# A change to a kernel

A Trainium2 kernel in raw Bass. Each change is traced through the code before it is run; then its result is given, and at the end why.

## The inputs

The reference program's inputs, by name, type and shape:

~~~text
x: float32 [16, 512, 64, 64]
L0_conv_K_w: float32 [49, 512]
L0_conv_K_b: float32 [49]
L0_conv_conv0_w: float32 [512, 512]
L0_conv_conv0_b: float32 [512]
L0_conv_ln_w: float32 [512, 7, 7]
L0_conv_ln_b: float32 [512, 7, 7]
L0_conv_conv1_w: float32 [512, 512]
L0_conv_conv1_b: float32 [512]
L1_conv_weights1: float32 [64, 64, 64, 64]
L1_conv_weights2: float32 [64, 64, 64, 64]
~~~

## The kernel

This version passes the check below. Parts that the changes do not touch are left out, as marked.

~~~python
import numpy as np
from contextlib import ExitStack
import concourse.bass as bass
from concourse import mybir
from concourse.alu_op_type import AluOpType as ALU
F32 = mybir.dt.float32
ACT = mybir.ActivationFunctionType
AX = mybir.AxisListType
P = 128
B, C, H, W = 16, 512, 64, 64
HW = H * W
K = 7
TAPS = K * K
PAD = K // 2
T = C // P
GN_EPS = 1e-5
LN_EPS = 1e-5
GN_CH = 16
EROWS = 8
KBLK = H // EROWS + 1
WP = W + 2 * PAD
ERUN = KBLK * WP
XCH = EROWS * ERUN
COPIES = 4
LOADED = 2
QCH = P // (COPIES * EROWS)
QUADS = P // (QCH * EROWS)
SLOTS = QCH * QUADS
G = C // SLOTS
JQ = 2
BAND = 3 * EROWS - 1
BROW = COPIES * BAND * JQ
WIN = 2 * EROWS * JQ
XR = 4
WR = 4
GH = G // 2
TK = 64
HALF = HW // 2
NB = 512
PE_AT = {0: ["mean"], 1: ["var"], 3: ["logit_bias", "logits0"], 4: ["logits1", "logits2"],
# ... lines 41 to 44 left out
DVE_AT = {0: ["group_mean"], 1: ["group_var"], 2: ["group_rstd"], 3: ["logit_bias", "logits0"],
# ... lines 46 to 50 left out
STATS_AT = 24
XP_AT = {1 + 2 * u: u for u in range(2 * T)}
EXP_AT = 7
ROOT_AT, LN_ROOT_AT = 1, 21
BORDER_AT = {4 + 2 * u: u for u in range(2 * T)}
IMAGE_AT = 18
BAND_AT = 25
BANDS_IN = 27
AHEAD = 2
EXPAND_AHEAD = 3
ETURN_AT = [9, 11, 13, 15]
def layer0(nc, x_in, y_out, xpad, band, kw_t, k_b, c0_t, c0_b, c1_t, c1_b, ln_w, ln_b, consts, batches):
    with ExitStack() as ctx:
        def sb(name, shape):
            return ctx.enter_context(nc.sbuf_tensor(name, shape, F32))
        def sem(name):
            return ctx.enter_context(nc.semaphore(name))
# ... lines 68 to 117 left out
        def bank(name):
            return ctx.enter_context(nc.psum_tensor(name, [P, NB], F32))
# ... lines 120 to 144 left out
        passed = sem("passed")
# ... lines 146 to 171 left out
        NCONST = 16 * 17
        RIMS = 7
        block = ctx.enter_context(nc.Block())
        def over_batches(eng, body, peeled=1):
            body(None)
            if batches > peeled:
                with eng.Fori(0, batches - peeled) as b:
                    body(b)
            for b in range(max(batches - peeled, 0), batches):
                body(b)
        def plan(b):
            if b is None:
                return False, 0
            if isinstance(b, int) and b == batches - 1:
                return True, None
            return True, b + 1
        @block.sync
        def _(sp):
            for dst, src in ((kw, kw_t), (kb2, k_b), (c0, c0_t), (c1, c1_t), (c0b, c0_b), (c1b, c1_b),
                             (lnw, ln_w), (lnb, ln_b), (ident, consts["ident"]), (group_avg, consts["group_avg"]),
                             (all_avg, consts["all_avg"]), (peer, consts["peer"]), (both, consts["both"]),
                             (fold, consts["fold"]), (slot_sel, consts["slot_sel"]), (step_mask, consts["step_mask"]),
                             (ch_mask, consts["ch_mask"])):
                sp.dma_start(dst[:], src).then_inc(consts_in, 16)
            sp.wait_ge(xs_clear, 1)
            def load_bands(b, h):
                if not (isinstance(b, int) and b == 0):
                    sp.wait_ge(expanded, b * (2 * G) - 2 * G + 2 * GH * (h + 1) + 2)
                    sp.sem_inc(sp_passed, 1)
                sp.wait_ge(band_stored, b * (16 * T) + 16 * T)
                sp.sem_inc(sp_passed, 1)
                for j in range(COPIES):
                    for ch in range(QCH):
                        off = (GH * h * SLOTS + ch) * BROW + j * BAND * JQ
                        row = band[b, off:off + WIN]
                        src = bass.AP(row.tensor, row.offset, [[JQ, EROWS], [QCH * BROW, GH * QUADS], [1, WIN]])
                        p0 = (j * QCH + ch) * EROWS
                        sp.dma_start(bands[p0:p0 + EROWS, GH * QUADS * h:GH * QUADS * (h + 1), :], src
                                     ).then_inc(bands_in[h], 16)
            def load_step(b, g):
                sp.wait_ge(step_done, b * G + g + 1)
                img = xpad[b, g * SLOTS * XCH:(g + 1) * SLOTS * XCH].rearrange("(q p w) -> p q w", q=QUADS, w=ERUN)
                for j in range(LOADED):
                    sp.dma_start(xs[32 * j:32 * j + 32, g % XR, :, 0:ERUN - j], img[:, :, j:ERUN]).then_inc(xs_in[g % XR], 16)
            def store_steps(b, g):
                sp.wait_ge(evacuated, b * G + g + 1 + 2)
                sp.sem_inc(sp_passed, 1)
                s = (g // 2) % 2
                img = y_out[b].rearrange("(s g) (k e) w -> e s g k w", g=G, e=EROWS)
                for e in range(EROWS):
                    sp.dma_start(img[e, :, g - 1:g + 1], stage[e::EROWS, s].rearrange("p g (k w) -> p g k w", w=W)
                                 ).then_inc(stored[s], 16)
            def first_steps(b, g):
                if g == 0:
                    for half in range(2):
                        sp.wait_ge(xp_stored[half], b * (16 * T) + 16 * T)
                load_step(b, g)
            def batch(b, last):
                for g in range(G):
                    if g + XR < G:
                        load_step(b, g + XR)
                    elif not last:
                        first_steps(b + 1, g + XR - G)
                    if g == 2:
                        load_bands(b, 1)
                    if g == BANDS_IN and not last:
                        load_bands(b + 1, 0)
                    if g % 2:
                        store_steps(b, g)
            load_bands(0, 0)
            for g in range(XR):
                first_steps(0, g)
            with sp.Fori(0, batches - 1) as b:
                batch(b, False)
            batch(batches - 1, True)
# ... lines 247 to 250 left out
            def load_image(b, u):
                t, part = u // 2, slice(HALF * (u % 2), HALF * (u % 2) + HALF)
                pool.dma_start(xt[:, t, part], x_in[b, t * P:(t + 1) * P].rearrange("c h w -> c (h w)")[:, part]
                               ).then_inc(x_in_s[t], 16)
# ... lines 255 to 295 left out
            def body(b):
                conv, a = plan(b)
                for g in range(G):
                    if conv and g + EXPAND_AHEAD < G:
                        expand(b, g + EXPAND_AHEAD)
                    elif a is not None and g + EXPAND_AHEAD >= G:
                        expand(a, g + EXPAND_AHEAD - G)
                    if a is not None:
                        prep_at(a, g)
# ... lines 305 to 311 left out
        def _(act):
            act.wait_ge(consts_in, NCONST)
            act.sem_inc(evacuated, 2)
            for s in range(2):
                act.sem_inc(stored[s], 16)
            def pad_copy(b, u):
                t, half = divmod(u, 2)
                act.wait_ge(x_in_s[t], b * 32 + 32)
                if u >= 2 or not (isinstance(b, int) and b == 0):
                    act.wait_ge(xp_stored[half], b * (16 * T) + 16 * t)
                src = xt[:, t, :].rearrange("p (k h w) -> p h k w", h=EROWS, w=W)
                for lo, hi, k in ((0, 4, 0),) if half == 0 else ((4, EROWS - PAD, 0), (EROWS - PAD, EROWS, 1)):
                    rows = src[:, 0:EROWS - PAD] if k == 0 else src[:, EROWS - PAD:EROWS]
                    rows = rows[:, ::-1][:, lo - (EROWS - PAD) * k:hi - (EROWS - PAD) * k]
                    ins = nc.scalar.copy(xp[:, lo:hi, k:k + KBLK - 1, PAD:PAD + W], rows)
                ins.then_inc(x_padded, 1)
            def evacuate(b, g):
                s = (g // 2) % 2
                act.wait_ge(step_done, b * G + g + 1 + XR)
                if g == 0:
                    act.wait_ge(pe_step["cbias"], b + 1)
                    act.wait_ge(evacuated, b * G + 2)
                    nc.scalar.copy(cbias[:], bias_ps[:, 0:G]).then_inc(cbias_set, 1)
                    act.wait_ge(cbias_set, b + 1)
                if g % 2 == 0:
                    act.wait_ge(stored[s], b * (16 * EROWS * G // 4) + 16 * EROWS * (g // 4) + 16)
                nc.scalar.activation(stage[:, s, g % 2, :], conv_ps[g % 2][:], ACT.Identity,
                                     bias=cbias[:, g:g + 1]).then_inc(evacuated, 1)
            def prep_at(b, g):
                if g in XP_AT:
                    pad_copy(b, XP_AT[g])
                if g == ROOT_AT:
                    act.wait_ge(s_var, b + 1)
                    nc.scalar.activation(root[:], var[:], ACT.Sqrt).then_inc(act_root, 1)
                if g == EXP_AT:
                    act.wait_ge(s_nzmax, b + 1)
                    nc.scalar.activation(z[:], z[:], ACT.Exp, bias=nzmax[:, 0:1], accum_out=esum[:, 0:1]).then_inc(act_exp, 1)
                if g in ETURN_AT:
                    r = ETURN_AT.index(g)
                    act.wait_ge(pe_step["eturn"], 4 * b + r + 1)
                    if r >= 2:
                        act.wait_ge(pe_step["taps"], b * 16 + 4 * (r - 1))
                    nc.scalar.copy(e_t[:, r % 2, :], eturn_ps[:]).then_inc(act_eturn, 1)
                if g == LN_ROOT_AT:
                    act.wait_ge(s_lnvar, b + 1)
                    nc.scalar.activation(ln_s[:, 3:4], ln_s[:, 2:3], ACT.Sqrt).then_inc(act_root, 1)
            def body(b):
                conv, a = plan(b)
                for g in range(G):
                    if conv:
                        evacuate(b, g)
                    if a is not None:
                        prep_at(a, g)
            over_batches(act, body)
            for s in range(2):
                act.wait_ge(stored[s], batches * 16 * EROWS * G // 4 + 16)
        @block.vector
        def _(dve):
# ... lines 370 to 374 left out
            def done(ins):
                ins.then_inc(dve_step, 1)
                n[0] += 1
            def settle():
                dve.wait_ge(dve_step, base[0] + n[0])
            def shift(b, g):
                half = LOADED * QCH * EROWS
                dve.wait_ge(xs_in[g % XR], b * (16 * LOADED * G // XR) + 16 * LOADED * (g // XR + 1))
                v.tensor_copy(xs[half:2 * half, g % XR, :, 0:ERUN - LOADED], xs[0:half, g % XR, :, LOADED:ERUN]
                              ).then_inc(shifted, 1)
            def stats_of(b, i):
                t, k = divmod(i, HW // NB)
                if k == 0:
                    dve.wait_ge(x_in_s[t], b * 32 + 32)
                done(v.bn_stats(stats[:, t, k, :], xt[:, t, k * NB:(k + 1) * NB]))
            def stats_end(b):
                settle()
                dve.sem_inc(passed, 1)
                for t in range(T):
                    done(v.bn_aggr(mv[:, t, :], stats[:, t].rearrange("p i s -> p (i s)")))
                settle()
                dve.sem_inc(s_stat, 1)
            def group_mean(b):
                dve.wait_ge(pe_step["mean"], b + 1)
                dve.wait_ge(pads_set, RIMS * T * b + 1)
                done(v.tensor_copy(mean[:], mean_ps))
                settle()
                done(v.tensor_tensor(dev[:], mv[:, :, 0], mean[:], ALU.subtract))
                settle()
                done(v.tensor_tensor(dev[:], dev[:], dev[:], ALU.mult))
                settle()
                v.tensor_tensor(dev[:], dev[:], mv[:, :, 1], ALU.add).then_inc(s_dev, 1)
            def group_var(b):
                dve.wait_ge(pe_step["var"], b + 1)
                v.tensor_scalar(var[:], var_ps, GN_EPS, None, ALU.add).then_inc(s_var, 1)
# ... lines 410 to 426 left out
            def logit_bias(b):
                dve.wait_ge(pe_step["zbias"], b + 1)
                done(v.tensor_tensor(zbias[:], kb2[:], zb_ps, ALU.subtract))
                settle()
            def logits(b, i):
                dve.wait_ge(pe_step["logits"], 4 * b + i + 1)
                v.tensor_scalar(z[:, i * NB:(i + 1) * NB], turn_ps[i % 2][:], zbias[:, 0:1], None, ALU.add).then_inc(s_z, 1)
            def logit_max(b):
                dve.wait_ge(s_z, 4 * b + 4)
                v.tensor_reduce(zmax[:], z[:], AX.X, ALU.max).then_inc(s_zmax, 1)
            def peer_max(b):
                dve.wait_ge(pe_step["peer"], b + 1)
                done(v.tensor_tensor(nzmax[:], zmax[:], peer_ps, ALU.max))
                settle()
                v.tensor_scalar(nzmax[:], nzmax[:], -1.0, None, ALU.mult).then_inc(s_nzmax, 1)
            def total(b):
                dve.wait_ge(pe_step["total"], b + 1)
                v.reciprocal(rsum[:], tot_ps).then_inc(s_rsum, 1)
            def turned(b, k):
                for i in (2 * k, 2 * k + 1):
                    dve.wait_ge(pe_step["xturn"], 32 * b + i + 1)
                    if k:
                        dve.wait_ge(pe_step["taps"], 16 * b + k)
                    v.tensor_copy(x_t[:, i % 2, :], turn_ps[i % 2][:]).then_inc(s_xt, 1)
            def normalise(b):
                dve.wait_ge(pe_step["taps"], 16 * b + 16)
                dve.wait_ge(s_rsum, b + 1)
                v.tensor_scalar(taps_n[:], taps_ps[:], rsum[:, 0:1], None, ALU.mult).then_inc(s_tapsn, 1)
            def taps(b):
                dve.wait_ge(pe_step["fold"], b + 1)
                for t in range(T):
                    done(v.tensor_scalar(fil[:, t, :], fil_ps[:, t, :], mean[:, t:t + 1], rstd[:, t:t + 1],
                                         ALU.subtract, ALU.mult))
                settle()
                dve.sem_inc(s_fil, 1)
            def conv0(b):
                dve.wait_ge(pe_step["conv0"], b + 1)
                done(v.tensor_tensor(fil0[:], fil2_ps, c0b[:].unsqueeze(2).broadcast_to([P, T, TAPS]), ALU.add))
                settle()
                done(v.bn_stats(fstat[:], fil0[:].rearrange("p t k -> p (t k)")))
                settle()
                dve.sem_inc(passed, 1)
                v.bn_aggr(fmv[:], fstat[:]).then_inc(s_fmv, 1)
            def ln_mean(b):
                dve.wait_ge(pe_step["lnm"], b + 1)
                done(v.tensor_copy(ln_s[:, 0:1], lnm_ps))
                settle()
                done(v.tensor_tensor(ln_s[:, 1:2], fmv[:, 0:1], ln_s[:, 0:1], ALU.subtract))
                settle()
                done(v.tensor_tensor(ln_s[:, 1:2], ln_s[:, 1:2], ln_s[:, 1:2], ALU.mult))
                settle()
                v.tensor_tensor(ln_s[:, 1:2], ln_s[:, 1:2], fmv[:, 1:2], ALU.add).then_inc(s_lndev, 1)
            def ln_var(b):
                dve.wait_ge(pe_step["lnv"], b + 1)
                v.tensor_scalar(ln_s[:, 2:3], lnv_ps, LN_EPS, None, ALU.add).then_inc(s_lnvar, 1)
# ... lines 482 to 533 left out
            def body(b):
                conv, a = plan(b)
                if a is None:
                    more = False
                else:
                    more = not (isinstance(a, int) and a == batches - 1)
                    n[0], base[0] = 0, a * DVE_STEPS + chunks + T
                for g in range(G):
                    if conv and g + AHEAD < G:
                        shift(b, g + AHEAD)
                    elif a is not None and g + AHEAD >= G:
                        shift(a, g + AHEAD - G)
                    if a is not None:
                        for name in DVE_AT.get(g, ()):
                            pieces[name](a)
                    if more and g >= STATS_AT:
                        for i in range(per_step):
                            stats_of(a + 1, per_step * (g - STATS_AT) + i)
                        if g == G - 1:
                            stats_end(a + 1)
                if more:
                    assert n[0] == DVE_STEPS, n
# ... lines 556 to 560 left out
        def _(pe):
# ... lines 562 to 564 left out
            def conv_step(b, g, s):
# ... lines 566 to 576 left out
                if s == 1:
                    ins.then_inc(step_done, 1)
            def mean_(b):
                pe.wait_ge(s_stat, b + 1)
                mm(mean_ps, group_avg[:], mv[:, :, 0], start=True, stop=True).then_inc(pe_step["mean"], 1)
            def var_(b):
                pe.wait_ge(s_dev, b + 1)
                mm(var_ps, group_avg[:], dev[:], start=True, stop=True).then_inc(pe_step["var"], 1)
            def logit_bias(b):
                pe.wait_ge(s_kws, b + 1)
                for h in range(2):
                    for t in range(T):
                        ins = mm(zb_ps[TK * h:TK * h + TK], kws[:, t, :], mean[:, t:t + 1], start=t == 0, stop=t == T - 1)
                ins.then_inc(pe_step["zbias"], 1)
# ... lines 591 to 600 left out
            def peer_max(b):
                pe.wait_ge(s_zmax, b + 1)
                mm(peer_ps, peer[:], zmax[:], start=True, stop=True).then_inc(pe_step["peer"], 1)
            def total(b):
                pe.wait_ge(act_exp, b + 1)
                mm(tot_ps, both[:], esum[:], start=True, stop=True).then_inc(pe_step["total"], 1)
# ... lines 607 to 634 left out
            def taps(b):
                pe.wait_ge(s_tapsn, b + 1)
                for t in range(T):
                    ins = mm(fil_ps[:, t, :], taps_n[:, t * P:(t + 1) * P], fold[:], start=t == 0, stop=t == T - 1,
                             skip_group_check=True)
                ins.then_inc(pe_step["fold"], 1)
            def dense(b, weights, src, dst, ready, signal):
                pe.wait_ge(ready, b + 1)
                for o in range(T):
                    for t in range(T):
                        ins = mm(dst[:, o, :], weights[:, t, o * P:(o + 1) * P], src[:, t, :], start=t == 0, stop=t == T - 1)
                ins.then_inc(signal, 1)
            def ln_mean(b):
                pe.wait_ge(s_fmv, b + 1)
                mm(lnm_ps, all_avg[:], fmv[:, 0:1], start=True, stop=True).then_inc(pe_step["lnm"], 1)
            def ln_var(b):
                pe.wait_ge(s_lndev, b + 1)
                mm(lnv_ps, all_avg[:], ln_s[:, 1:2], start=True, stop=True).then_inc(pe_step["lnv"], 1)
            def bias_fold(b):
                pe.wait_ge(s_fmask, b + 1)
                if not (isinstance(b, int) and b == 0):
                    pe.wait_ge(cbias_set, b)
                for t in range(T):
                    ins = mm(bias_ps[:, 0:G], slot_sel[:, t, :], fmask[:, t, :], start=t == 0, stop=t == T - 1)
                ins.then_inc(pe_step["cbias"], 1)
# ... lines 660 to 667 left out
            def body(b):
                conv, a = plan(b)
                for g in range(G):
                    work = PE_AT.get(g, ()) if a is not None else ()
                    if conv:
                        conv_step(b, g, 0)
                    for name in work[:-1]:
                        steps[name](a)
                    if conv:
                        conv_step(b, g, 1)
                    for name in work[-1:]:
                        steps[name](a)
            over_batches(pe, body)
DVE_STEPS = 84
# ... lines 682 to 698 left out
    def taps(a):
        return a.reshape(*a.shape[:-1], K, K)[..., ::-1, :].reshape(a.shape)
    def rows(a):
        return np.ascontiguousarray(a.reshape(T, P, -1).transpose(1, 0, 2))
# ... lines 703 to 709 left out
FCH = 64
HALFK = H // 2 + 1
SGRP = FCH // GN_CH
RI = 2
SPEC = W * RI
KQ = 16
def forward(nc, y_out, spec, consts, batches):
    with ExitStack() as ctx:
        def sb(name, shape):
            return ctx.enter_context(nc.sbuf_tensor(name, shape, F32))
        def sem(name):
            return ctx.enter_context(nc.semaphore(name))
        img = sb("img", [P, 2, FCH, W])
        zh = sb("zh", [P, 2, 2, FCH, HALFK])
        xh = sb("xh", [P, 2, HALFK, SPEC])
        half_avg = sb("half_avg", [P, P])
        fh = sb("fh", [P, RI, 2 * HALFK])
        fw = sb("fw", [P, SPEC])
        st = sb("st", [P, SGRP, 2, 6])
        mv = sb("mv1", [P, SGRP, 2])
# ... lines 730 to 735 left out
        h_ps = [ctx.enter_context(nc.psum_tensor(f"h_ps{i}", [P, NB], F32)) for i in range(2)]
        w_ps = [ctx.enter_context(nc.psum_tensor(f"w_ps{i}", [P, NB], F32)) for i in range(2)]
        s_ps = ctx.enter_context(nc.psum_tensor("s_ps", [P, NB], F32))
# ... lines 739 to 744 left out
        zh_done = sem("zh_done")
        w_done = sem("w_done")
        xh_done = sem("xh_done")
        spec_out = sem("spec_out")
        spec_free = sem("spec_free")
        dve_step = sem("f_dve_step")
        passed = sem("f_passed")
        NH = FCH // 4
        NW = HALFK // 3
        STEPS = 20
        block = ctx.enter_context(nc.Block())
        def pairs(eng, body):
            with eng.Fori(0, batches // 2) as i:
                for k in range(2):
                    body(2 * i + k, k, 2 * i)
        @block.sync
        def _(sp):
            for dst, src in ((half_avg, consts["half_avg"]), (fh, consts["fh"]), (fw, consts["fw"])):
                sp.dma_start(dst[:], src).then_inc(consts_in, 16)
            def body(b, k, b0):
                sp.wait_ge(img_used, b + 1)
                for blk in range(2):
                    lo = blk * (C - FCH)
                    sp.dma_start(img[FCH * blk:FCH * (blk + 1), k], y_out[b, lo:lo + FCH].rearrange("c h w -> h c w")
                                 ).then_inc(img_in[k], 16)
            pairs(sp, body)
        @block.gpsimd
        def _(pool):
            def body(b, k, b0):
                pool.wait_ge(xh_done, b * NW + NW + 2)
                pool.dma_start(spec[:, :, b, :].rearrange("k c s -> c k s"), xh[:, k]).then_inc(spec_out, 16)
                pool.wait_ge(spec_out, b * 16 + 16)
                pool.sem_inc(spec_free, 1)
            pairs(pool, body)
        @block.vector
        def _(dve):
            v = nc.vector
            counts = []
            def body(b, k, b0):
                n = [0]
                def done(ins):
                    ins.then_inc(dve_step, 1)
                    n[0] += 1
                def settle():
                    dve.wait_ge(dve_step, b * STEPS + n[0])
                dve.wait_ge(img_in[k], b0 * 16 + 32)
                flat = img[:, k].rearrange("p c w -> p (c w)")
                size = GN_CH * W
                for g in range(SGRP):
                    for i in range(2):
                        done(v.bn_stats(st[:, g, i, :], flat[:, size * g + NB * i:size * g + NB * (i + 1)]))
                settle()
                dve.sem_inc(passed, 1)
                for g in range(SGRP):
                    done(v.bn_aggr(mv[:, g, :], st[:, g].rearrange("p i s -> p (i s)")))
                settle()
                dve.sem_inc(s_stat, 1)
                dve.wait_ge(pe_mean, b + 1)
                done(v.tensor_copy(mean[:], s_ps[:, 0:SGRP]))
                settle()
                done(v.tensor_tensor(dev[:], mv[:, :, 0], mean[:], ALU.subtract))
                settle()
                done(v.tensor_tensor(dev[:], dev[:], dev[:], ALU.mult))
                settle()
                v.tensor_tensor(dev[:], dev[:], mv[:, :, 1], ALU.add).then_inc(s_dev, 1)
                dve.wait_ge(pe_var, b + 1)
                v.tensor_scalar(var[:], s_ps[:, SGRP:2 * SGRP], GN_EPS, None, ALU.add).then_inc(s_var, 1)
                dve.wait_ge(s_root, b + 1)
                dve.wait_ge(s_norm, b * SGRP + 1)
                done(v.reciprocal(rstd[:], root[:]))
                settle()
                done(v.tensor_tensor(newt[:], rstd[:], rstd[:], ALU.mult))
                dve.wait_ge(s_var, b + 1)
                settle()
                done(v.tensor_tensor(newt[:], newt[:], var[:], ALU.mult))
                settle()
                done(v.tensor_scalar(newt[:], newt[:], -0.5, 1.5, ALU.mult, ALU.add))
                settle()
                v.tensor_tensor(rstd[:], rstd[:], newt[:], ALU.mult).then_inc(dve_step, 1)
                n[0] += 1
                settle()
                for g in range(SGRP):
                    part = flat[:, size * g:size * (g + 1)]
                    v.tensor_scalar(part, part, mean[:, g:g + 1], rstd[:, g:g + 1], ALU.subtract, ALU.mult).then_inc(s_norm, 1)
                counts.append(n[0])
                for i in range(NW):
                    dve.wait_ge(w_done, b * NW + i + 2)
                    if i == 0:
                        dve.wait_ge(spec_free, b + 1)
                    v.tensor_copy(xh[:, k, 3 * i:3 * i + 3, :].rearrange("p k s -> p (k s)"), w_ps[(k * NW + i) % 2][:, 0:3 * SPEC]
                                  ).then_inc(xh_done, 1)
            dve.sem_inc(xh_done, 2)
            dve.sem_inc(s_norm, 1)
            dve.sem_inc(spec_free, 2)
            pairs(dve, body)
            assert counts[0] == STEPS, counts
        @block.scalar
        def _(act):
            act.sem_inc(zh_done, 2)
            def body(b, k, b0):
                act.wait_ge(s_var, b + 1)
                nc.scalar.activation(root[:], var[:], ACT.Sqrt).then_inc(s_root, 1)
                for i in range(NH):
                    act.wait_ge(h_done, b * NH + i + 1)
                    if i == 0:
                        act.wait_ge(w_done, b0 * NW + 1)
                    src = h_ps[i % 2][:, 0:4 * 2 * HALFK].rearrange("p (c g k) -> p c g k", c=4, g=2)
                    nc.scalar.copy(zh[:, k, :, 4 * i:4 * i + 4, :].rearrange("p g c k -> p c g k"), src).then_inc(zh_done, 1)
            pairs(act, body)
        @block.tensor
        def _(pe):
            mm = nc.tensor.matmul
            pe.wait_ge(consts_in, 48)
            pe.sem_inc(img_used, 2)
            def body(b, k, b0):
                pe.wait_ge(s_stat, b + 1)
                mm(s_ps[:, 0:SGRP], half_avg[:], mv[:, :, 0], start=True, stop=True).then_inc(pe_mean, 1)
                pe.wait_ge(s_dev, b + 1)
                mm(s_ps[:, SGRP:2 * SGRP], half_avg[:], dev[:], start=True, stop=True).then_inc(pe_var, 1)
                pe.wait_ge(s_norm, b * SGRP + SGRP + 1)
                for i in range(NH):
                    pe.wait_ge(zh_done, b * NH + i + 1)
                    for c in range(4):
                        for r in range(RI):
                            ins = mm(h_ps[i % 2][FCH * r:FCH * r + FCH, 2 * HALFK * c:2 * HALFK * (c + 1)],
                                     img[:, k, 4 * i + c, :], fh[:, r, :], start=True, stop=True)
                    ins.then_inc(h_done, 1)
                pe.wait_ge(h_done, b * NH + NH)
                pe.sem_inc(img_used, 1)
                pe.wait_ge(zh_done, b * NH + NH + 2)
                for i in range(NW):
                    pe.wait_ge(xh_done, b * NW + i + 1)
                    for j in range(3):
                        lhs = zh[:, k].rearrange("p g c k -> p (g c) k")[:, :, 3 * i + j]
                        ins = mm(w_ps[(k * NW + i) % 2][:, SPEC * j:SPEC * (j + 1)], lhs, fw[:], start=True, stop=True)
                    ins.then_inc(w_done, 1)
            pe.sem_inc(w_done, 1)
            pairs(pe, body)
def mix(nc, w1, w2, spec, mixed, cols, consts, batches):
    with ExitStack() as ctx:
        def sb(name, shape):
            return ctx.enter_context(nc.sbuf_tensor(name, shape, F32))
        def sem(name):
            return ctx.enter_context(nc.semaphore(name))
        rows_a = sb("rows_a", [P, 2, FCH, 2 * W])
        rows_b = sb("rows_b", [P, 2, FCH, 2 * W])
        even = sb("even", [P, 2, KQ, 2 * FCH])
        xk = sb("xk", [P, 2, batches, W, RI])
        xr = sb("xr", [P, 2, W, RI, batches])
        yk = sb("yk", [P, W // 4, P])
        yt = sb("yt", [P, batches * P])
        zt = sb("zt", [P, batches * P])
        gw = sb("gw", [P, P])
        m_ps = [ctx.enter_context(nc.psum_tensor(f"m_ps{i}", [P, NB], F32)) for i in range(2)]
        c_ps = [ctx.enter_context(nc.psum_tensor(f"c_ps{i}", [P, NB], F32)) for i in range(2)]
        consts_in = sem("m_consts_in")
        cleared = sem("m_cleared")
        w_in = [sem("w_in0"), sem("w_in1")]
        w0_in = sem("w0_in")
        xk_in = [sem("xk_in0"), sem("xk_in1")]
        turned = sem("m_turned")
        even_parts = sem("even_parts")
        even_done = sem("even_done")
        mixed_done = sem("mixed_done")
        y_copied = sem("y_copied")
        y_out = sem("y_out")
        yt_in = sem("yt_in")
        passed = sem("m_passed")
        c_done = sem("c_done")
        c_copied = sem("c_copied")
        z_out = sem("z_out")
        NC = batches * P // NB
        RB = RI * batches
        block = ctx.enter_context(nc.Block())
        def frequencies(eng, body):
            body(0, 0, 1, True)
            with eng.Fori(0, HALFK // 4) as i:
                for j in range(4):
                    body(4 * i + 1 + j, (1 + j) % 2, j // 2, j % 2 == 0)
        @block.sync
        def _(sp):
            sp.dma_start(gw[:], consts["gw"]).then_inc(consts_in, 16)
            for blk, w in ((0, w1), (1, w2)):
                sp.dma_start(rows_a[FCH * blk:FCH * (blk + 1), 1, :, 0:W], w[:, :, 0, :]).then_inc(w0_in, 16)
            def load_rows(kx, ring):
                for blk, w in ((0, w1), (1, w2)):
                    part = slice(FCH * blk, FCH * (blk + 1))
                    sp.dma_start(rows_a[part, ring].rearrange("p o (r w) -> p o r w", r=2), w[:, :, bass.ds(kx, 2), :]
                                 ).then_inc(w_in[ring], 16)
                    sp.dma_start(rows_b[part, ring].rearrange("p o (r w) -> p o r w", r=2), w[:, :, bass.ds(H - 1 - kx, 2), :]
                                 ).then_inc(w_in[ring], 16)
            def load_spec(kx, par):
                sp.dma_start(xk[:, par], spec[kx].rearrange("c b (k r) -> c b k r", r=RI)).then_inc(xk_in[par], 16)
            def load_mixed(kx):
                sp.dma_start(yt[:], mixed[kx].rearrange("s b c -> s (b c)")).then_inc(yt_in, 16)
            load_spec(0, 0)
            load_rows(1, 0)
            load_spec(1, 1)
            with sp.Fori(0, HALFK // 4 - 1) as i:
                for j in range(4):
                    kx = 4 * i + 1 + j
                    if j % 2 == 0:
                        sp.wait_ge(even_done, 4 * kx)
                        load_rows(kx + 2, 1 - j // 2)
                    sp.wait_ge(turned, kx)
                    load_spec(kx + 1, j % 2)
                    sp.wait_ge(y_out, kx * 128)
                    sp.sem_inc(passed, 1)
                    sp.wait_ge(c_done, kx * NC)
                    load_mixed(kx - 1)
            for kx in range(HALFK - 4, HALFK + 1):
                if kx == HALFK - 4:
                    sp.wait_ge(even_done, 4 * kx)
                    load_rows(kx + 2, 1)
                if kx + 1 < HALFK:
                    sp.wait_ge(turned, kx)
                    load_spec(kx + 1, (kx + 1) % 2)
                sp.wait_ge(y_out, kx * 128)
                sp.sem_inc(passed, 1)
                sp.wait_ge(c_done, kx * NC)
                load_mixed(kx - 1)
        @block.vector
        def _(dve):
            v = nc.vector
            v.memset(even[:], 0.0).then_inc(cleared, 1)
            dve.wait_ge(cleared, 1)
            def body(kx, par, ring, first):
                a_row, b_row = (0, 1) if first else (1, 0)
                a, bb = rows_a[:, ring], rows_b[:, ring]
                if isinstance(kx, int):
                    dve.wait_ge(w0_in, 32)
                    bb, b_row = a, 0
                elif first:
                    dve.wait_ge(w_in[ring], 16 * (kx - 1 - 2 * ring) + 64)
                a = a[:, :, W * a_row:W * (a_row + 1)]
                bb = bb[:, :, W * b_row:W * (b_row + 1)]
                for i in range(W // KQ):
                    dve.wait_ge(mixed_done, 4 * kx + i + 3)
                    for blk in range(2):
                        part = slice(FCH * blk, FCH * (blk + 1))
                        out = even[part, i % 2, :, FCH * blk:FCH * (blk + 1)].rearrange("p k o -> p o k")
                        top = W - KQ * i
                        if i == 0:
                            v.tensor_tensor(out[:, :, 0:1], a[part, :, 0:1], bb[part, :, 0:1], ALU.add).then_inc(even_parts, 1)
                            v.tensor_tensor(out[:, :, 1:KQ], a[part, :, 1:KQ], bb[part, :, W - KQ + 1:W][:, :, ::-1], ALU.add
                                            ).then_inc(even_parts, 1)
                        else:
                            v.tensor_tensor(out, a[part, :, KQ * i:KQ * (i + 1)], bb[part, :, top - KQ + 1:top + 1][:, :, ::-1],
                                            ALU.add).then_inc(even_parts, 1)
                    dve.wait_ge(even_parts, 10 * kx + 2 * i + 4)
                    dve.sem_inc(even_done, 1)
            frequencies(dve, body)
        @block.scalar
        def _(act):
            act.sem_inc(y_copied, 2)
            act.sem_inc(c_copied, 2)
            def turn(kx, par):
                act.wait_ge(xk_in[par], (kx - par) * 8 + 16)
                act.wait_ge(mixed_done, 4 * kx)
                nc.scalar.copy(xr[:, par], xk[:, par].rearrange("p b k r -> p k r b")).then_inc(turned, 1)
            def mix_out(kx):
                for i in range(4):
                    act.wait_ge(mixed_done, 4 * kx + i + 1 + 4)
                    if i == 0:
                        act.wait_ge(y_out, kx * 128)
                    nc.scalar.copy(yk[:, 4 * i:4 * i + 4].rearrange("p s c -> p (s c)"), m_ps[i % 2][:]
                                   ).then_inc(y_copied, 1)
                act.wait_ge(y_copied, 4 * kx + 4 + 2)
                dst = mixed[kx].rearrange("(s q r) b c -> q r b s c", q=4, r=RI)
                for q in range(4):
                    for r in range(RI):
                        p0 = q * 32 + r * batches
                        act.dma_start(dst[q, r], yk[p0:p0 + batches]).then_inc(y_out, 16)
            def inverse_out(kx):
                for i in range(NC):
                    act.wait_ge(c_done, kx * NC + i + 1 + NC)
                    if i == 0:
                        act.wait_ge(z_out, kx * 32)
                    nc.scalar.copy(zt[:, NB * i:NB * (i + 1)], c_ps[i % 2][:]).then_inc(c_copied, 1)
                act.wait_ge(c_copied, kx * NC + NC + 2)
                dst = cols.rearrange("w r b c -> w r (b c)")
                act.dma_start(dst[:, kx, :], zt[0:W]).then_inc(z_out, 16)
                im = H + (kx > 0) if isinstance(kx, int) and kx in (0, HALFK - 1) else H // 2 + kx
                act.dma_start(dst[:, im, :], zt[W:2 * W]).then_inc(z_out, 16)
            turn(0, 0)
            mix_out(0)
            turn(1, 1)
            mix_out(1)
            inverse_out(0)
            with act.Fori(1, HALFK // 2 - 1) as i:
                for j in range(2):
                    turn(2 * i + j, j)
                    mix_out(2 * i + j)
                    inverse_out(2 * i + j - 1)
            for kx in range(HALFK - 3, HALFK):
                turn(kx, kx % 2)
                mix_out(kx)
                inverse_out(kx - 1)
            inverse_out(HALFK - 1)
            act.wait_ge(z_out, HALFK * 32)
        @block.tensor
        def _(pe):
            mm = nc.tensor.matmul
            pe.wait_ge(consts_in, 16)
            pe.wait_ge(cleared, 1)
            pe.sem_inc(mixed_done, 4)
            pe.sem_inc(c_done, NC)
            def products(kx, par):
                pe.wait_ge(turned, kx + 1)
                for i in range(4):
                    pe.wait_ge(even_done, 4 * kx + i + 1)
                    pe.wait_ge(y_copied, 4 * kx + i + 1)
                    for s in range(4):
                        for q in range(4):
                            kw = 16 * i + 4 * s + q
                            lhs = xr[:, par, kw].rearrange("p r b -> p (r b)")
                            ins = mm(m_ps[i % 2][32 * q:32 * q + RB, P * s:P * (s + 1)], lhs, even[:, i % 2, kw % KQ, :],
                                     start=True, stop=True)
                    ins.then_inc(mixed_done, 1)
            def inverse(kx):
                pe.wait_ge(yt_in, 16 * kx + 16)
                for i in range(NC):
                    pe.wait_ge(c_copied, kx * NC + i + 1)
                    mm(c_ps[i % 2][:], gw[:], yt[:, NB * i:NB * (i + 1)], start=True, stop=True).then_inc(c_done, 1)
            products(0, 0)
            with pe.Fori(0, HALFK // 2) as i:
                for j in range(2):
                    products(2 * i + 1 + j, 1 - j)
                    inverse(2 * i + j)
            inverse(HALFK - 1)
def backward(nc, y_out, cols, consts, batches):
    with ExitStack() as ctx:
        def sb(name, shape):
            return ctx.enter_context(nc.sbuf_tensor(name, shape, F32))
        def sem(name):
            return ctx.enter_context(nc.semaphore(name))
        zb = sb("zb", [P, 2, W // 2, P])
        xb = sb("xb", [P, 2, HW])
        gh = sb("gh", [P, P])
        ps = [ctx.enter_context(nc.psum_tensor(f"d_ps{i}", [P, NB], F32)) for i in range(4)]
# ... lines 1085 to 1090 left out
        ND = W // 2 // 4
        block = ctx.enter_context(nc.Block())
        def pairs(eng, body):
            with eng.Fori(0, batches // 2) as i:
                for k in range(2):
                    body(2 * i + k, k, 2 * i)
        @block.sync
        def _(sp):
            sp.dma_start(gh[:], consts["gh"]).then_inc(consts_in, 16)
            for k in range(2):
                sp.sem_inc(outs[k], 16)
            def body(b, k, b0):
                src = cols[:, 0:H, b, :].rearrange("(u v) r c -> v r u c", v=2)
                for v in range(2):
                    if v == 0:
                        sp.wait_ge(added, b * ND - ND + 4 + 2 * ND)
                    sp.dma_start(zb[H * v:H * (v + 1), k], src[v]).then_inc(zb_in[k], 16)
                sp.wait_ge(outs[k], b0 * 16 + 16)
                for blk in range(2):
                    lo = blk * (C - FCH)
                    sp.dma_start(xb[FCH * blk:FCH * (blk + 1), k], y_out[b, lo:lo + FCH].rearrange("c h w -> c (h w)")
                                 ).then_inc(xb_in[k], 16)
            pairs(sp, body)
        @block.tensor
        def _(pe):
            pe.wait_ge(consts_in, 16)
            def body(b, k, b0):
                pe.wait_ge(zb_in[k], b0 * 16 + 32)
                for i in range(ND):
                    pe.wait_ge(added, b * ND + i + 1 + 2 * ND)
                    for j in range(4):
                        ins = nc.tensor.matmul(ps[i % 4][:, P * j:P * (j + 1)], zb[:, k, 4 * i + j, :], gh[:], start=True, stop=True)
                    ins.then_inc(d_done, 1)
            pairs(pe, body)
        @block.vector
        def _(dve):
            dve.sem_inc(added, 4 + 2 * ND)
            def body(b, k, b0):
                dve.wait_ge(xb_in[k], b0 * 16 + 32)
                img = xb[:, k].rearrange("p (h w) -> p w h", w=W)
                for i in range(ND):
                    dve.wait_ge(d_done, b * ND + i + 1)
                    cols_ = img[:, 8 * i:8 * i + 8, :]
                    nc.vector.tensor_tensor(cols_, ps[i % 4][:].rearrange("p (w h) -> p w h", w=8), cols_, ALU.add).then_inc(added, 1)
            pairs(dve, body)
        @block.scalar
        def _(act):
            def body(b, k, b0):
                act.wait_ge(added, b * ND + ND + 4 + 2 * ND)
                for blk in range(2):
                    lo = blk * (C - FCH)
                    act.dma_start(y_out[b, lo:lo + FCH].rearrange("c h w -> c (h w)"), xb[FCH * blk:FCH * (blk + 1), k]
                                  ).then_inc(outs[k], 16)
            pairs(act, body)
            for k in range(2):
                act.wait_ge(outs[k], 16 * batches + 16)
def layer1_constants():
    f = np.float32
    n = np.arange(H)
    turn = (n[:, None] * n[None]) % H
    cos, sin = np.cos(2 * np.pi * turn / H), np.sin(2 * np.pi * turn / H)
    cos[turn == H // 4] = cos[turn == 3 * H // 4] = 0
    sin[turn == H // 2] = 0
    fh = np.zeros((2, H, RI, 2, HALFK))
    for g in range(2):
        fh[g, :, 0, g], fh[g, :, 1, g] = cos[:, :HALFK], -sin[:, :HALFK]
    fw = np.zeros((RI, W, W, RI))
    fw[0, :, :, 0], fw[1, :, :, 0], fw[0, :, :, 1], fw[1, :, :, 1] = cos, sin, -sin, cos
# ... lines 1159 to 1172 left out
def build(nc, ap, out, consts):
    def scratch(name, shape):
        return nc.dram_tensor(name, shape, F32).ap()
# ... lines 1176 to 1183 left out
_OUT = ((B, C, H, W), "float32")
def kernel(x, L0_conv_K_w, L0_conv_K_b, L0_conv_conv0_w, L0_conv_conv0_b, L0_conv_ln_w, L0_conv_ln_b,
# ... lines 1186 to 1196 left out
    ap = {n[3:]: nc.dram_tensor(n, a.shape, F32, kind="ExternalInput").ap() for n, a in arrays.items()}
    out = nc.dram_tensor("out", _OUT[0], F32, kind="ExternalOutput").ap()
# ... lines 1199 to 1202 left out
~~~

## The check

Each version is built for the chip and then run in the instruction-level simulator with its race detector on. The run must end, and the outputs must be finite and agree with the reference within bounds. A version can fail by a data race, a semaphore race, a deadlock, NaN or inf, wrong values, a read of memory that it has not written, or a refusal by the build. The simulator fills memory that was never written with NaN and refuses most reads of bytes that still belong to an earlier tile.

## Change 1, to the kernel above

~~~diff
--- before.py
+++ after.py
@@ -752,11 +752,14 @@
         NH = FCH // 4
         NW = HALFK // 3
         STEPS = 20
+        MEAN_CHUNK, VAR_CHUNK, ROOT_CHUNK = 9, 12, 14
         block = ctx.enter_context(nc.Block())
-        def pairs(eng, body):
-            with eng.Fori(0, batches // 2) as i:
+        def pairs(eng, body, ahead=0):
+            with eng.Fori(0, batches // 2 - ahead) as i:
                 for k in range(2):
                     body(2 * i + k, k, 2 * i)
+            for b in range(batches - 2 * ahead, batches):
+                body(b, b % 2, b - b % 2)
         @block.sync
         def _(sp):
             for dst, src in ((half_avg, consts["half_avg"]), (fh, consts["fh"]), (fw, consts["fw"])):
@@ -827,41 +830,48 @@
                     part = flat[:, size * g:size * (g + 1)]
                     v.tensor_scalar(part, part, mean[:, g:g + 1], rstd[:, g:g + 1], ALU.subtract, ALU.mult).then_inc(s_norm, 1)
                 counts.append(n[0])
-                for i in range(NW):
-                    dve.wait_ge(w_done, b * NW + i + 2)
-                    if i == 0:
-                        dve.wait_ge(spec_free, b + 1)
-                    v.tensor_copy(xh[:, k, 3 * i:3 * i + 3, :].rearrange("p k s -> p (k s)"), w_ps[(k * NW + i) % 2][:, 0:3 * SPEC]
-                                  ).then_inc(xh_done, 1)
-            dve.sem_inc(xh_done, 2)
             dve.sem_inc(s_norm, 1)
-            dve.sem_inc(spec_free, 2)
             pairs(dve, body)
             assert counts[0] == STEPS, counts
         @block.scalar
         def _(act):
             act.sem_inc(zh_done, 2)
-            def body(b, k, b0):
+            act.sem_inc(xh_done, 2)
+            act.sem_inc(spec_free, 2)
+            def take_root(b):
                 act.wait_ge(s_var, b + 1)
                 nc.scalar.activation(root[:], var[:], ACT.Sqrt).then_inc(s_root, 1)
+            def body(b, k, b0):
                 for i in range(NH):
                     act.wait_ge(h_done, b * NH + i + 1)
                     if i == 0:
                         act.wait_ge(w_done, b0 * NW + 1)
                     src = h_ps[i % 2][:, 0:4 * 2 * HALFK].rearrange("p (c g k) -> p c g k", c=4, g=2)
                     nc.scalar.copy(zh[:, k, :, 4 * i:4 * i + 4, :].rearrange("p g c k -> p c g k"), src).then_inc(zh_done, 1)
-            pairs(act, body)
+                    if i == ROOT_CHUNK and not (isinstance(b, int) and b == batches - 1):
+                        take_root(b + 1)
+                for i in range(NW):
+                    act.wait_ge(w_done, b * NW + i + 2)
+                    if i == 0:
+                        act.wait_ge(spec_free, b + 1)
+                    nc.scalar.copy(xh[:, k, 3 * i:3 * i + 3, :].rearrange("p k s -> p (k s)"), w_ps[(k * NW + i) % 2][:, 0:3 * SPEC]
+                                   ).then_inc(xh_done, 1)
+            take_root(0)
+            pairs(act, body, 1)
         @block.tensor
         def _(pe):
             mm = nc.tensor.matmul
             pe.wait_ge(consts_in, 48)
             pe.sem_inc(img_used, 2)
-            def body(b, k, b0):
+            def mean_(b):
                 pe.wait_ge(s_stat, b + 1)
                 mm(s_ps[:, 0:SGRP], half_avg[:], mv[:, :, 0], start=True, stop=True).then_inc(pe_mean, 1)
+            def var_(b):
                 pe.wait_ge(s_dev, b + 1)
                 mm(s_ps[:, SGRP:2 * SGRP], half_avg[:], dev[:], start=True, stop=True).then_inc(pe_var, 1)
+            def body(b, k, b0):
                 pe.wait_ge(s_norm, b * SGRP + SGRP + 1)
+                more = not (isinstance(b, int) and b == batches - 1)
                 for i in range(NH):
                     pe.wait_ge(zh_done, b * NH + i + 1)
                     for c in range(4):
@@ -869,6 +879,10 @@
                             ins = mm(h_ps[i % 2][FCH * r:FCH * r + FCH, 2 * HALFK * c:2 * HALFK * (c + 1)],
                                      img[:, k, 4 * i + c, :], fh[:, r, :], start=True, stop=True)
                     ins.then_inc(h_done, 1)
+                    if i == MEAN_CHUNK and more:
+                        mean_(b + 1)
+                    if i == VAR_CHUNK and more:
+                        var_(b + 1)
                 pe.wait_ge(h_done, b * NH + NH)
                 pe.sem_inc(img_used, 1)
                 pe.wait_ge(zh_done, b * NH + NH + 2)
@@ -879,7 +893,9 @@
                         ins = mm(w_ps[(k * NW + i) % 2][:, SPEC * j:SPEC * (j + 1)], lhs, fw[:], start=True, stop=True)
                     ins.then_inc(w_done, 1)
             pe.sem_inc(w_done, 1)
-            pairs(pe, body)
+            mean_(0)
+            var_(0)
+            pairs(pe, body, 1)
 def mix(nc, w1, w2, spec, mixed, cols, consts, batches):
     with ExitStack() as ctx:
         def sb(name, shape):
@@ -926,43 +942,47 @@
             sp.dma_start(gw[:], consts["gw"]).then_inc(consts_in, 16)
             for blk, w in ((0, w1), (1, w2)):
                 sp.dma_start(rows_a[FCH * blk:FCH * (blk + 1), 1, :, 0:W], w[:, :, 0, :]).then_inc(w0_in, 16)
-            def load_rows(kx, ring):
-                for blk, w in ((0, w1), (1, w2)):
-                    part = slice(FCH * blk, FCH * (blk + 1))
-                    sp.dma_start(rows_a[part, ring].rearrange("p o (r w) -> p o r w", r=2), w[:, :, bass.ds(kx, 2), :]
-                                 ).then_inc(w_in[ring], 16)
-                    sp.dma_start(rows_b[part, ring].rearrange("p o (r w) -> p o r w", r=2), w[:, :, bass.ds(H - 1 - kx, 2), :]
-                                 ).then_inc(w_in[ring], 16)
+            def load_rows(kx, ring, blk):
+                w = (w1, w2)[blk]
+                part = slice(FCH * blk, FCH * (blk + 1))
+                sp.dma_start(rows_a[part, ring].rearrange("p o (r w) -> p o r w", r=2), w[:, :, bass.ds(kx, 2), :]
+                             ).then_inc(w_in[ring], 16)
+                sp.dma_start(rows_b[part, ring].rearrange("p o (r w) -> p o r w", r=2), w[:, :, bass.ds(H - 1 - kx, 2), :]
+                             ).then_inc(w_in[ring], 16)
             def load_spec(kx, par):
                 sp.dma_start(xk[:, par], spec[kx].rearrange("c b (k r) -> c b k r", r=RI)).then_inc(xk_in[par], 16)
             def load_mixed(kx):
                 sp.dma_start(yt[:], mixed[kx].rearrange("s b c -> s (b c)")).then_inc(yt_in, 16)
-            load_spec(0, 0)
-            load_rows(1, 0)
-            load_spec(1, 1)
-            with sp.Fori(0, HALFK // 4 - 1) as i:
-                for j in range(4):
-                    kx = 4 * i + 1 + j
+            def step(kx, j):
+                peeled = isinstance(kx, int)
+                if not peeled or kx + 2 < HALFK:
+                    sp.wait_ge(turned, kx + 1)
+                    sp.sem_inc(passed, 1)
+                    load_spec(kx + 2, (j + 1) % 2)
+                if not peeled or 1 <= kx < HALFK - 3:
+                    first = kx - j % 2
                     if j % 2 == 0:
                         sp.wait_ge(even_done, 4 * kx)
-                        load_rows(kx + 2, 1 - j // 2)
-                    sp.wait_ge(turned, kx)
-                    load_spec(kx + 1, j % 2)
-                    sp.wait_ge(y_out, kx * 128)
+                        sp.sem_inc(passed, 1)
+                    load_rows(first + 2, 1 - j // 2, j % 2)
+                if not peeled or kx >= 2:
+                    sp.wait_ge(y_out, (kx - 1) * 128)
                     sp.sem_inc(passed, 1)
-                    sp.wait_ge(c_done, kx * NC)
-                    load_mixed(kx - 1)
-            for kx in range(HALFK - 4, HALFK + 1):
-                if kx == HALFK - 4:
-                    sp.wait_ge(even_done, 4 * kx)
-                    load_rows(kx + 2, 1)
-                if kx + 1 < HALFK:
-                    sp.wait_ge(turned, kx)
-                    load_spec(kx + 1, (kx + 1) % 2)
-                sp.wait_ge(y_out, kx * 128)
-                sp.sem_inc(passed, 1)
-                sp.wait_ge(c_done, kx * NC)
-                load_mixed(kx - 1)
+                    sp.wait_ge(c_done, (kx - 1) * NC)
+                    sp.sem_inc(passed, 1)
+                    load_mixed(kx - 2)
+            load_spec(0, 0)
+            for blk in range(2):
+                load_rows(1, 0, blk)
+            load_spec(1, 1)
+            step(0, 3)
+            for kx in range(1, 5):
+                step(kx, kx - 1)
+            with sp.Fori(1, HALFK // 4 - 1) as i:
+                for j in range(4):
+                    step(4 * i + 1 + j, j)
+            for kx in range(HALFK - 4, HALFK + 2):
+                step(kx, (kx - 1) % 4)
         @block.vector
         def _(dve):
             v = nc.vector
@@ -1026,21 +1046,21 @@
                 act.dma_start(dst[:, kx, :], zt[0:W]).then_inc(z_out, 16)
                 im = H + (kx > 0) if isinstance(kx, int) and kx in (0, HALFK - 1) else H // 2 + kx
                 act.dma_start(dst[:, im, :], zt[W:2 * W]).then_inc(z_out, 16)
+            def step(kx, par):
+                if not isinstance(kx, int) or kx + 1 < HALFK:
+                    turn(kx + 1, 1 - par)
+                mix_out(kx)
+                if not isinstance(kx, int) or kx >= 2:
+                    inverse_out(kx - 2)
             turn(0, 0)
-            mix_out(0)
-            turn(1, 1)
-            mix_out(1)
-            inverse_out(0)
-            with act.Fori(1, HALFK // 2 - 1) as i:
+            for kx in range(4):
+                step(kx, kx % 2)
+            with act.Fori(2, HALFK // 2) as i:
                 for j in range(2):
-                    turn(2 * i + j, j)
-                    mix_out(2 * i + j)
-                    inverse_out(2 * i + j - 1)
-            for kx in range(HALFK - 3, HALFK):
-                turn(kx, kx % 2)
-                mix_out(kx)
-                inverse_out(kx - 1)
-            inverse_out(HALFK - 1)
+                    step(2 * i + j, j)
+            step(HALFK - 1, 0)
+            for kx in range(HALFK - 2, HALFK):
+                inverse_out(kx)
             act.wait_ge(z_out, HALFK * 32)
         @block.tensor
         def _(pe):
@@ -1066,12 +1086,15 @@
                 for i in range(NC):
                     pe.wait_ge(c_copied, kx * NC + i + 1)
                     mm(c_ps[i % 2][:], gw[:], yt[:, NB * i:NB * (i + 1)], start=True, stop=True).then_inc(c_done, 1)
-            products(0, 0)
-            with pe.Fori(0, HALFK // 2) as i:
+            for kx in range(2):
+                products(kx, kx)
+            with pe.Fori(1, HALFK // 2) as i:
                 for j in range(2):
-                    products(2 * i + 1 + j, 1 - j)
-                    inverse(2 * i + j)
-            inverse(HALFK - 1)
+                    products(2 * i + j, j)
+                    inverse(2 * i + j - 2)
+            products(HALFK - 1, 0)
+            for kx in range(HALFK - 3, HALFK):
+                inverse(kx)
 def backward(nc, y_out, cols, consts, batches):
     with ExitStack() as ctx:
         def sb(name, shape):
~~~

### Trace

1. The hunks in order.
 - Forward constants and `pairs`: chunk numbers 9, 12, 14 are added, and `ahead` peels the last pair.
 - Forward vector: the `w_ps` to `xh` copies leave, with their waits on `w_done` and `spec_free`.
 - Forward scalar: takes those copies and the initial increments of `xh_done` and `spec_free`. The square root of batch b+1 moves into batch b.
 - Forward tensor: `mean_(b + 1)` and `var_(b + 1)` move into the chunks of batch b (`s_ps`, `mv`, `dev`).
 - Mix sync: `load_rows` is split by `blk`, and a new `step(kx, j)` touches `xk`, `rows_a`, `rows_b`, `yt`, `w_in`, `xk_in`, `yt_in`.
 - Mix scalar: `turn` runs one ahead and `inverse_out` lags by two.
 - Mix tensor: `inverse` lags by two.

2. Forward `pairs`. With batches 16 and ahead 1, the Fori covers i = 0..6 (b = 0..13). The tail is b = 14, 15 with k = 0, 1 and b0 = 14. With ahead 0 the tail is `range(16, 16)`, which is empty. At b = 15, `more` is False and `take_root` is skipped, so roots and means are each taken for 0..15 once.

3. Does Vector now overwrite `mean` while batch b's normalise still reads it? The removed `w_done` wait used to cover this. The copy into `mean` for b+1 waits `pe_mean` b+2. That comes from `mean_(b + 1)`, after chunk 9 of body b, which starts with `pe.wait_ge(s_norm, b * SGRP + SGRP + 1)`. All four normalises of b precede it. `rstd` has its own wait, `s_norm, b * SGRP + 1`. `mv` and `dev` are rewritten only after `pe_mean` and `pe_var` of the previous batch. Ordered.

4. `s_ps` is one bank written by TensorE and read by Vector, and the Trainium skill's PSUM page makes a simultaneous access to one bank and quadrant an error. `mean_(b + 1)` waits `s_stat` b+2. Vector signals that only after it has waited `s_var, b + 1`, which is the completion of its last `s_ps` read for b. `var_` waits `s_dev`, which follows the settled copy of the mean. No overlap remains.

5. Can the forward engines lock?
 - Scalar at chunk 14 waits `s_var` b+2. That needs `var_`, issued after chunk 12 of 16.
 - Chunk 15 on TensorE needs `zh_done` b*16+16, which with the initial 2 means copies through chunk 13. Those precede the root.
 - Image b+1 needs `img_used` b+2, which is the end of batch b-1's chunks. No cycle.
 - The `xh` copies keep the values: `w_done` b*11+i+2, initial `xh_done` 2, `spec_free` b+1. A Scalar read of PSUM into SBUF is legal.

6. Mix, sync, first trips.
 - `step(0, 3)`: waits `turned` 1, loads spec 2 into half 0.
 - `step(1, 0)`: `turned` 2, spec 3 into half 1; `even_done` 4; `load_rows(3, 1, 0)`, the first half (blk 0) of rows 3 and 4. Ring 1 held only the kx 0 rows, done at `even_done` 4.
 - `step(2, 1)`: spec 4 into half 0; `first` is 1, so `load_rows(3, 1, 1)`, blk 1; then `y_out` 128, `c_done` NC, mixed 0.
 - `step(3, 2)`: `even_done` 12, `load_rows(5, 0, 0)`. `step(4, 3)`: `load_rows(5, 0, 1)`.
 So each row pair now needs two consecutive steps, j even for blk 0 and j odd for blk 1.

7. Middle trips. `sp.Fori(1, HALFK // 4 - 1)` has HALFK = 33, so i = 1..6 and kx = 5..28. The last trip i = 6 has kx 25..28: `load_rows(27, 1, 0)`, `load_rows(27, 1, 1)`, `load_rows(29, 0, 0)`, `load_rows(29, 0, 1)`. Complete so far.

8. Last trips: `for kx in range(HALFK - 4, HALFK + 2)` is 29..34, with the guard `1 <= kx < HALFK - 3`, that is kx < 30.
 - kx 29, j 0: 29 < 30 holds, `even_done` 116, `load_rows(31, 1, 0)`.
 - kx 30, j 1: 30 < 30 is false, so `load_rows(31, 1, 1)` is never issued.
 - kx 31 to 34: also false.
 The old code loaded both blocks at kx == HALFK - 4. Is the second block loaded elsewhere? The prologue's only direct `load_rows` calls are `load_rows(1, 0, blk)`, and every other `load_rows` call comes from `step`. No.

9. What does Vector wait for? Its `body` at kx = 31 comes from `4 * i + 1 + j` with i = 7, j = 2, so ring = 1 and first is True. The wait is `w_in[ring], 16 * (kx - 1 - 2 * ring) + 64` = 16*28 + 64 = 512. Increments of `w_in[1]`: pairs 3, 7, 11, 15, 19, 23, 27 give 7*64 = 448, and pair 31 gives only blk 0's two transfers, 32. The total is 480. As a check on the formula, kx = 3 waits 64 and gets 64, and kx = 27 waits 448 and gets 448. The wait for 512 can never be met.

10. Consequences. Vector stops before kx 31, so `even_done` stays at 4*31 = 124. TensorE's `products(31)` waits 125, Scalar's `mix_out(31)` waits for `mixed_done`, and sync waits on `y_out` or `c_done`. Nothing else increments `w_in[1]`. The stale blk 1 rows are never consumed, because the wait stands before the additions.

11. Does another fault come before it?
 - `xk` half reuse: spec kx+2 waits `turned` kx+1, the completion of the read of kx. Fine.
 - `xr`: `turn(kx + 1)` waits `mixed_done` 4*(kx+1), which with the initial 4 means products through kx-1. Fine.
 - `yt`: mixed kx-2 waits `c_done` (kx-1)*NC, the initial NC plus inverses through kx-3. Its DRAM source waits `y_out` (kx-1)*128, and `mix_out` issues no later stores until the previous ones reach their full count. Fine.
 - `w_in` halves: the next load of a ring waits `even_done` after Vector's use, so no later increment fills an earlier count.
 - Early progress: TensorE's `inverse(kx - 2)` needs mixed kx-2, loaded in sync step kx. That step's waits need only `turn(kx)`, Vector's kx-1 and `mix_out(kx - 2)`. No earlier cycle.

12. Semaphore declarations, `build` and parts of `kernel` are left out; none of the counts above rests on them.

13. Weighing: the forward move is ordered throughout, and the mix loops are ordered up to kx 30. The guard `kx < HALFK - 3` drops one half load, leaving `w_in[1]` at 480 against 512 on every schedule. The forecast is a run that never ends.

Verdict before the run: it deadlocks (chance of passing: 3 in 100).

### Result

The version deadlocked.

~~~text
DeadlockException: Deadlock detected!
simulate(): machine quiescent with 5 timeline(s) still parked — deadlock:
  The program has branches, so an instruction said to be still to come may never run.
  Core 0: DVE is stuck at I-9766 (FusedRegOps, just before kernel.py:1008): w_in1 (Sem185) is 480 and must be >= 512. Everything found on this core that adds to it has run; SP I-7948 (DMACopy, kernel.py:950) is the last in program order.
  Core 0: SP is stuck at I-7970 (EventSemaphore, just before kernel.py:955): c_done (Sem197) is 120 and must be >= 124. PE I-8851 (Matmult, kernel.py:1088) adds 1 on each pass of its loop, and PE is stuck in that loop at I-8872; 19 more instructions would add to it.
  Core 0: PL is stuck at I-9089 (EventSemaphore): barrier_Pool_Activation_PE_DVE_SP_gather (Sem96) is 0 and must be >= 4. ACT I-9080 (Drain, just after kernel.py:1048) would add 1, but comes 74 instructions after I-8446, where ACT is stuck; 7 more instructions would add to it.
  Core 0: PE is stuck at I-8872 (EventSemaphore, just before kernel.py:1081): even_done (Sem191) is 124 and must be >= 125. DVE I-8037 (EventSemaphore, just before kernel.py:1012) adds 1 on each pass of its loop, and DVE is stuck in that loop at I-9766; 15 more instructions would add to it.
  Core 0: ACT is stuck at I-8446 (RegisterAlu, just before kernel.py:1030): mixed_done (Sem192) is 128 and must be >= 129. PE I-8778 (Matmult, kernel.py:1081) adds 1 on each pass of its loop, and PE is stuck in that loop at I-8872; 11 more instructions would add to it.
~~~

## Trying a fix

Step 8 found it, and step 9 the count: the message's DVE line, w_in1 480 against 512, is the missing `load_rows(31, 1, 1)`, two transfers of 16, dropped at kx 30 by `1 <= kx < HALFK - 3`. The guard must admit 30 and still refuse 31.

~~~diff
--- before.py
+++ after.py
@@ -960,5 +960,5 @@
                     sp.sem_inc(passed, 1)
                     load_spec(kx + 2, (j + 1) % 2)
-                if not peeled or 1 <= kx < HALFK - 3:
+                if not peeled or 1 <= kx < HALFK - 2:
                     first = kx - j % 2
                     if j % 2 == 0:
~~~

Step 30 has j 1 and first 29, so it loads blk 1 of pair 31 into ring 1 and brings `w_in[1]` to 512. Ring 1 was already released by `even_done` 116 in step 29. Step 31 stays excluded, so no pair 33 is read. The tails give `c_done` 132 for mixed 32 and products and inverses through 32. The remaining risk is a race in the last steps or in left-out lines, hidden so far by the deadlock; it looks small. Chance of passing: 92 in 100.

The patched version passed the check.

The run confirms that the simulated run ends, with no race and outputs within bounds; the patched version was not run on a chip. The patch cures the fault: it supplies the missing transfers and gives up no overlap and no part of the change. The count needs only kx 30. Admitting kx 31 as well would load blk 0 of pair 33 into ring 0, rows that Vector never reads.

## Why change 1 failed

The rule comes from the code: a wait for a count passes only if the increments issued can reach it, so both halves of each row pair have to be loaded. Before the change, `load_rows(kx + 2, 1)` at `kx == HALFK - 4` loaded both blocks in one call. A chip would hang too, since no instruction supplies the rest; the Trainium skill's page on debugging hangs lists an unsatisfiable semaphore wait as a cause (not run on a chip).

The trace in hindsight. Steps 8 and 9 decided it, and both hold.

One statement is false. Step 11 says a sync step's waits "need only `turn(kx)`, Vector's kx-1 and `mix_out(kx - 2)`". The code also has `sp.wait_ge(c_done, (kx - 1) * NC)`, which needs inverses through kx-3. That adds no cycle, since TensorE runs `inverse(kx - 3)` before `products(kx)`.

The first result settles step 10's "`y_out` or `c_done`": sync is parked on `c_done`. The patched version's pass bears out steps 2 to 5 and 11 in their outcome: no second fault was hidden behind the deadlock.

To carry over. When a load done in one step is split over several steps, recheck the guards at both ends of the loop so that every piece that is waited for gets all its parts, and total the semaphore's increments against the consumer's last wait.
